# Expert phase: deeper token-gather ring, shorter output ring, and the output-slot wait recomputed to match

A Trainium2 kernel in raw Bass, reviewed for correctness before it was run.

## The reference

~~~python
import numpy as np
import jax
import jax.numpy as jnp
def _softmax(x, axis=-1):
    return jax.nn.softmax(x, axis=axis)
def _gelu(x):
    return jax.nn.gelu(x, approximate=True)
def _silu(x):
    return jax.nn.silu(x)
def _sigmoid(x):
    return jax.nn.sigmoid(x)
def _layernorm(x, axis=-1, eps=1e-05):
    m = jnp.mean(x, axis=axis, keepdims=True)
    v = jnp.var(x, axis=axis, keepdims=True)
    return (x - m) / jnp.sqrt(v + eps)
def _scatter_add(tgt, idx, src, axis=0):
    return tgt.at[idx].add(src)
def _segment_sum(src, seg, n):
    return jax.ops.segment_sum(src, seg, n)
kernel_name = 'mk_conv_attn_hybrid_d2_conv_nhwc768_r4_b21587'
def setup_inputs(seed: int=0):
    np.random.seed(seed)
    _w = jnp.asarray
    def _rec_inputs():
        import jax
        import jax.numpy as jnp
        _gk = jax.random.key(seed)
        x = -4.65e-05 + 0.9999 * jax.random.normal(jax.random.fold_in(_gk, 1), (16, 16, 16, 192), jnp.float32)
        return x
    x = _rec_inputs()
    def _L0_conv_setup():
        import jax, jax.numpy as jnp
        import numpy as np
        RATE = 0.25
        def _low_mask(w, h):
            line = int((w * h * RATE) ** 0.5 // 2)
            m = np.zeros((w, h), dtype=np.float32)
            m[w // 2 - line:w // 2 + line, h // 2 - line:h // 2 + line] = 1.0
            return jnp.asarray(m)
        def fft_low(x):
            xb = jnp.transpose(x, (0, 3, 2, 1))
            w, h = (xb.shape[-2], xb.shape[-1])
            mask = _low_mask(w, h)
            fft = jnp.fft.fftshift(jnp.fft.fft2(xb, norm='forward'), axes=(-2, -1))
            fft = fft * mask
            inv = jnp.fft.ifft2(jnp.fft.ifftshift(fft, axes=(-2, -1)), norm='forward').real
            inv = jnp.abs(inv)
            return jnp.transpose(inv, (0, 3, 2, 1))
        key = jax.random.key(seed)
        k_x, k_w1, k_b1, k_w2, k_b2 = jax.random.split(key, 5)
        B, H, W, C = (16, 16, 16, 192)
        Dh = int(C * 0.25)
        s1 = 1.0 / np.sqrt(C)
        s2 = 1.0 / np.sqrt(Dh)
        return {'x': jax.random.normal(k_x, (B, H, W, C), dtype=jnp.float32), 'W1': jax.random.uniform(k_w1, (Dh, C), jnp.float32, -s1, s1), 'b1': jax.random.uniform(k_b1, (Dh,), jnp.float32, -s1, s1), 'W2': jax.random.uniform(k_w2, (C, Dh), jnp.float32, -s2, s2), 'b2': jax.random.uniform(k_b2, (C,), jnp.float32, -s2, s2)}
    _L0_conv_all = _L0_conv_setup()
    _L0_conv_in = {k: v for k, v in _L0_conv_all.items() if k in ('W1', 'b1', 'W2', 'b2')}
    del _L0_conv_all
    def _L1_attn_setup():
        import jax, jax.numpy as jnp
        import numpy as np
        B, S, H_DIM = (8, 2048, 192)
        N_HEADS = 12
        HEAD_DIM = H_DIM // N_HEADS
        def rotate_half(x):
            x1, x2 = jnp.split(x, 2, axis=-1)
            return jnp.concatenate((-x2, x1), axis=-1)
        def rotary_emb(seq_len, dim, dtype):
            inv_freq = 1.0 / 10000.0 ** (jnp.arange(0, dim, 2, dtype=jnp.float32) / dim)
            seq = jnp.arange(seq_len, dtype=jnp.float32)
            freqs = jnp.einsum('i,j->ij', seq, inv_freq)
            emb = jnp.concatenate((freqs, freqs), axis=-1)
            return emb[None, :, None, :].astype(dtype)
        key = jax.random.key(seed)
        ks = jax.random.split(key, 7)
        sq = 1.0 / np.sqrt(H_DIM)
        return {'x': jax.random.normal(ks[0], (B, S, H_DIM), dtype=jnp.float32), 'Wq': jax.random.normal(ks[1], (H_DIM, H_DIM), dtype=jnp.float32) * sq, 'bq': jax.random.normal(ks[2], (H_DIM,), dtype=jnp.float32) * 0.02, 'Wk': jax.random.normal(ks[3], (H_DIM, HEAD_DIM), dtype=jnp.float32) * sq, 'bk': jax.random.normal(ks[4], (HEAD_DIM,), dtype=jnp.float32) * 0.02, 'Wv': jax.random.normal(ks[5], (H_DIM, HEAD_DIM), dtype=jnp.float32) * sq, 'bv': jax.random.normal(ks[6], (HEAD_DIM,), dtype=jnp.float32) * 0.02}
    _L1_attn_all = _L1_attn_setup()
    _L1_attn_in = {k: v for k, v in _L1_attn_all.items() if k in ('Wq', 'bq', 'Wk', 'bk', 'Wv', 'bv')}
    del _L1_attn_all
    def _L1_ffn_setup():
        import jax, jax.numpy as jnp
        import numpy as np
        K = 2
        key = jax.random.key(seed)
        ks = jax.random.split(key, 5)
        B, T, D, E, H = (2, 512, 192, 8, 384)
        x = jax.random.normal(ks[0], (B, T, D), dtype=jnp.float32)
        gate_w = jax.random.normal(ks[1], (E, D), dtype=jnp.float32) * (1.0 / np.sqrt(D))
        gate_bank = jax.random.normal(ks[2], (E, D, H), dtype=jnp.float32) * (1.0 / np.sqrt(D))
        up_bank = jax.random.normal(ks[3], (E, D, H), dtype=jnp.float32) * (1.0 / np.sqrt(D))
        down_bank = jax.random.normal(ks[4], (E, H, D), dtype=jnp.float32) * (1.0 / np.sqrt(H))
        return {'x': x, 'gate_w': gate_w, 'gate_bank': gate_bank, 'up_bank': up_bank, 'down_bank': down_bank}
    _L1_ffn_all = _L1_ffn_setup()
    _L1_ffn_in = {k: v for k, v in _L1_ffn_all.items() if k in ('gate_w', 'gate_bank', 'up_bank', 'down_bank')}
    del _L1_ffn_all
    return {'x': x, 'L0_conv_W1': _L0_conv_in['W1'], 'L0_conv_b1': _L0_conv_in['b1'], 'L0_conv_W2': _L0_conv_in['W2'], 'L0_conv_b2': _L0_conv_in['b2'], 'L1_attn_Wq': _L1_attn_in['Wq'], 'L1_attn_bq': _L1_attn_in['bq'], 'L1_attn_Wk': _L1_attn_in['Wk'], 'L1_attn_bk': _L1_attn_in['bk'], 'L1_attn_Wv': _L1_attn_in['Wv'], 'L1_attn_bv': _L1_attn_in['bv'], 'L1_ffn_gate_w': _L1_ffn_in['gate_w'], 'L1_ffn_gate_bank': _L1_ffn_in['gate_bank'], 'L1_ffn_up_bank': _L1_ffn_in['up_bank'], 'L1_ffn_down_bank': _L1_ffn_in['down_bank']}
def reference(x, L0_conv_W1, L0_conv_b1, L0_conv_W2, L0_conv_b2, L1_attn_Wq, L1_attn_bq, L1_attn_Wk, L1_attn_bk, L1_attn_Wv, L1_attn_bv, L1_ffn_gate_w, L1_ffn_gate_bank, L1_ffn_up_bank, L1_ffn_down_bank):
    import jax
    import jax.numpy as jnp
    def _L0_conv_ref(x, W1, b1, W2, b2):
        import jax, jax.numpy as jnp
        import numpy as np
        RATE = 0.25
        def _low_mask(w, h):
            line = int((w * h * RATE) ** 0.5 // 2)
            m = np.zeros((w, h), dtype=np.float32)
            m[w // 2 - line:w // 2 + line, h // 2 - line:h // 2 + line] = 1.0
            return jnp.asarray(m)
        def fft_low(x):
            xb = jnp.transpose(x, (0, 3, 2, 1))
            w, h = (xb.shape[-2], xb.shape[-1])
            mask = _low_mask(w, h)
            fft = jnp.fft.fftshift(jnp.fft.fft2(xb, norm='forward'), axes=(-2, -1))
            fft = fft * mask
            inv = jnp.fft.ifft2(jnp.fft.ifftshift(fft, axes=(-2, -1)), norm='forward').real
            inv = jnp.abs(inv)
            return jnp.transpose(inv, (0, 3, 2, 1))
        xs = jnp.einsum('bhwc,dc->bhwd', x, W1) + b1
        xs = jax.nn.gelu(xs, approximate=False)
        xs = fft_low(xs)
        xs = jnp.einsum('bhwd,cd->bhwc', xs, W2) + b2
        return x + xs
    def _L1_attn_ref(x, Wq, bq, Wk, bk, Wv, bv):
        import jax, jax.numpy as jnp
        import numpy as np
        B, S, H_DIM = (8, 2048, 192)
        N_HEADS = 12
        HEAD_DIM = H_DIM // N_HEADS
        def rotate_half(x):
            x1, x2 = jnp.split(x, 2, axis=-1)
            return jnp.concatenate((-x2, x1), axis=-1)
        def rotary_emb(seq_len, dim, dtype):
            inv_freq = 1.0 / 10000.0 ** (jnp.arange(0, dim, 2, dtype=jnp.float32) / dim)
            seq = jnp.arange(seq_len, dtype=jnp.float32)
            freqs = jnp.einsum('i,j->ij', seq, inv_freq)
            emb = jnp.concatenate((freqs, freqs), axis=-1)
            return emb[None, :, None, :].astype(dtype)
        b, s, _ = x.shape
        q = (x @ Wq + bq).reshape(b, s, N_HEADS, HEAD_DIM)
        k = (x @ Wk + bk).reshape(b, s, 1, HEAD_DIM)
        v = (x @ Wv + bv).reshape(b, s, 1, HEAD_DIM)
        k = jnp.broadcast_to(k, (b, s, N_HEADS, HEAD_DIM))
        v = jnp.broadcast_to(v, (b, s, N_HEADS, HEAD_DIM))
        pos = rotary_emb(s, HEAD_DIM, x.dtype)
        cos, sin = (jnp.cos(pos), jnp.sin(pos))
        q = q * cos + rotate_half(q) * sin
        k = k * cos + rotate_half(k) * sin
        scale = HEAD_DIM ** (-0.5)
        attn = jnp.einsum('bsid,bsjd->bsij', q, k) * scale
        attn = jax.nn.softmax(attn, axis=-1)
        out = jnp.einsum('bsij,bsjd->bsid', attn, v)
        return out.reshape(b, s, N_HEADS * HEAD_DIM)
    def _L1_ffn_ref(x, gate_w, gate_bank, up_bank, down_bank):
        import jax, jax.numpy as jnp
        import numpy as np
        K = 2
        logits = jnp.einsum('btd,ed->bte', x, gate_w)
        probs = jax.nn.softmax(logits, axis=-1)
        selected_probs, selected_idx = jax.lax.top_k(probs, K)
        selected_probs = selected_probs / (jnp.sum(selected_probs, axis=-1, keepdims=True) + 1e-08)
        a = jnp.einsum('btd,edh->bteh', x, gate_bank)
        u = jnp.einsum('btd,edh->bteh', x, up_bank)
        h = jax.nn.silu(a) * u
        y_all = jnp.einsum('bteh,ehd->bted', h, down_bank)
        y_sel = jnp.take_along_axis(y_all, selected_idx[..., None], axis=2)
        y = jnp.sum(y_sel * selected_probs[..., None], axis=2)
        return y
    def _gn(v, G=32, eps=1e-05):
        B_, H_, W_, C_ = v.shape
        g = v.reshape(B_, H_, W_, G, C_ // G)
        m = jnp.mean(g, axis=(1, 2, 4), keepdims=True)
        s = jnp.var(g, axis=(1, 2, 4), keepdims=True)
        return ((g - m) / jnp.sqrt(s + eps)).reshape(v.shape)
    def _ln_c(v, eps=1e-06):
        m = jnp.mean(v, axis=-1, keepdims=True)
        s = jnp.var(v, axis=-1, keepdims=True)
        return (v - m) / jnp.sqrt(s + eps)
    def _ln_t(v, eps=1e-05):
        m = jnp.mean(v, axis=-1, keepdims=True)
        s = jnp.var(v, axis=-1, keepdims=True)
        return (v - m) / jnp.sqrt(s + eps)
    def _to_tokens(v):
        B_, H_, W_, C_ = v.shape
        return v.reshape(B_, H_ * W_, C_)
    def _from_tokens(t, like):
        return t.reshape(like.shape)
    x = _L0_conv_ref(x, L0_conv_W1, L0_conv_b1, L0_conv_W2, L0_conv_b2)
    t = _to_tokens(x)
    t = t + _L1_attn_ref(_ln_t(t), L1_attn_Wq, L1_attn_bq, L1_attn_Wk, L1_attn_bk, L1_attn_Wv, L1_attn_bv)
    t = t + _L1_ffn_ref(_ln_t(t), L1_ffn_gate_w, L1_ffn_gate_bank, L1_ffn_up_bank, L1_ffn_down_bank)
    x = _from_tokens(t, x)
    return x
_drawn_inputs = setup_inputs
def setup_inputs(seed=0):
    import zlib
    import numpy as np
    out = dict(_drawn_inputs(seed))
    spreads = {}
    factors = {}
    for name, (base, spread) in spreads.items():
        noise = np.random.default_rng([zlib.crc32(name.encode()), seed]).standard_normal(out[name].shape)
        drawn = base * np.exp(spread * noise) if base else spread * noise
        out[name] = jnp.asarray(drawn.astype(out[name].dtype))
    for name, factor in factors.items():
        out[name] = (out[name] * factor).astype(out[name].dtype)
    return out
~~~

## The kernel before

This version passed the check below.

Parts that the change does not touch are left out, as marked.

~~~python
from contextlib import ExitStack
import concourse.bass as bass
from concourse import mybir
F32 = mybir.dt.float32
F32R = mybir.dt.float32r
I32 = mybir.dt.int32
ALU = mybir.AluOpType
ACT = mybir.ActivationFunctionType
AX = mybir.AxisListType
P = 128
IMAGES, SIDE, C = 16, 16, 192
SEQ = SIDE * SIDE
TOKENS = IMAGES * SEQ
DH = 48
DP = 64
CB = C - P
HEADS, HD = 12, 16
QW = C + 3 * HD
KC, VC = C, C + 2 * HD
EXPERTS, HID = 8, 384
TILES = TOKENS // P
QT = 4
QUADS = TILES // QT
HT, HR = 2, 4
LAG = 3
LAG_OUT = LAG + 1
RING = 2
XR = 12
AHEAD = XR - 2
YR = XR
SR = PADS = 4
TILES_USED = 2 * TOKENS // P + EXPERTS - 1
TILES_MAX = -(-TILES_USED // XR) * XR
GC = C + CB
ROW = GC + 8
EPS = 1e-5
SCALE = HD ** -0.5
def quad(i, s):
    return RING * i + s
def turned(i, r):
    return i + r // RING, r % RING
def made(n):
    return n + 1 + RING
def freed(n):
    return n + 1
def bcast(ap, axis, n):
    v = ap.unsqueeze(axis)
    shape = list(v.shape)
    shape[axis] = n
    return v.broadcast_to(shape)
def program(nc, x, xT, w1, w2, lowpass, wqkv, cos, sin, gate, wgu, down, tri, ident, iotas, ytab, out):
    rows = nc.dram_tensor("rows", [TOKENS + P, ROW], F32)
    x_tiles = x.rearrange("(t p) c -> p t c", p=P)
    row_tiles = rows[0:TOKENS, :].rearrange("(t p) c -> p t c", p=P)
    with ExitStack() as whole:
        def keep(name, shape, dt=F32):
            return whole.enter_context(nc.sbuf_tensor(name, shape, dt))
        wa_hi = keep("wa_hi", [P, EXPERTS, 2 * HID], F32R)
        wa_lo = keep("wa_lo", [P, EXPERTS, 2 * HID], F32R)
        wb_hi = keep("wb_hi", [P, EXPERTS, 2 * HID], F32R)
        wb_lo = keep("wb_lo", [P, EXPERTS, 2 * HID], F32R)
        wd = keep("wd", [P, EXPERTS, 3, 2, C], F32R)
        eye = keep("eye", [P, P])
        idx_map = keep("idx_map", [P, TILES_MAX, 2], I32)
        tile_exp = keep("tile_exp", [P, TILES_MAX], I32)
        switch = keep("switch", [P, TILES_MAX], I32)
        xs = keep("xs", [P, TILES, C])
        shift, rstd = keep("shift", [P, TILES]), keep("rstd", [P, TILES])
        lg = keep("lg", [P, TILES, EXPERTS])
        wqa, wqb = keep("wqa", [P, QW]), keep("wqb", [CB + 1, QW])
        ga, gb = keep("ga", [P, EXPERTS]), keep("gb", [CB, EXPERTS])
        cos_t, sin_t = keep("cos_t", [P, QT, 24]), keep("sin_t", [P, QT, 24])
        tables = [(dst[:, 2 * h:2 * h + 2, :], src.rearrange("(h p) d -> p h d", p=P))
                  for dst, src in ((cos_t, cos), (sin_t, sin)) for h in range(2)]
        later = [(wqa[:], wqkv[0:P, :]), (wqb[:], wqkv[P:C + 1, :]), (ga[:], gate[0:P, :]),
                 (gb[:], gate[P:C, :])] + tables
        down_in = whole.enter_context(nc.semaphore("down_in"))
        conv_phase(nc, xs, shift, rstd, x_tiles, xT, w1, w2, lowpass, wgu, wa_hi, wa_lo, wb_hi, wb_lo, ytab, eye, ident,
                   later, down, wd, down_in)
        attention_phase(nc, xs, shift, rstd, eye, wqa, wqb, cos_t, sin_t, ga, gb, rows, row_tiles, wd, down_in, lg, out)
        scattered = [whole.enter_context(nc.semaphore(f"scattered{s}")) for s in range(SR)]
        routing_phase(nc, lg, tri, iotas, row_tiles, idx_map, tile_exp, switch, out, scattered)
        expert_phase(nc, eye, rows, out, wa_hi, wa_lo, wb_hi, wb_lo, wd, idx_map, tile_exp, switch, scattered)
class Scope:
    def __init__(self, nc, stack, phase):
        self.nc, self.stack, self.phase = nc, stack, phase
    def sb(self, name, shape, dt=F32):
        return self.stack.enter_context(self.nc.sbuf_tensor(f"{self.phase}_{name}", shape, dt))
    def ps(self, name, shape):
        return self.stack.enter_context(self.nc.psum_tensor(f"{self.phase}_{name}", shape, F32))
    def sem(self, name):
        return self.stack.enter_context(self.nc.semaphore(f"{self.phase}_{name}"))
def conv_phase(nc, xs, shift, rstd, x_tiles, xT, w1, w2, lowpass, wgu, wa_hi, wa_lo, wb_hi, wb_lo, ytab, eye, ident,
               later, down, wd, down_in):
    with ExitStack() as stack:
        a = Scope(nc, stack, "conv")
        w1a, w1b = a.sb("w1a", [P, P]), a.sb("w1b", [CB + 1, P])
        w2s = a.sb("w2s", [P, C])
        lp = a.sb("lp", [P, 2, SEQ])
        y_bias = a.sb("y_bias", [P, 1])
        xta, xtb = a.sb("xta", [P, RING, QT * P]), a.sb("xtb", [CB + 1, RING, QT * P])
        g = a.sb("g", [P, RING, 2, 2, DP])
        g_hi, g_lo = a.sb("g_hi", [P, RING, 2, 2, DP], F32R), a.sb("g_lo", [P, RING, 2, 2, DP], F32R)
        yt = a.sb("yt", [P, RING, SEQ])
        yt_hl = a.sb("yt_hl", [P, RING, 2, SEQ], F32R)
        lp_hi, lp_lo = a.sb("lp_hi", [P, 2, SEQ], F32R), a.sb("lp_lo", [P, 2, SEQ], F32R)
        w2_hi, w2_lo = a.sb("w2_hi", [P, C], F32R), a.sb("w2_lo", [P, C], F32R)
        stage = a.sb("stage", [P, RING, 2, 2 * HID])
        stats, mv = a.sb("stats", [P, RING, QT, 6]), a.sb("mv", [P, RING, QT, 2])
        vtmp, half = a.sb("vtmp", [P, RING, QT]), a.sb("half", [P, 1])
        minus = a.sb("minus", [P, RING, QT])
        ps_w1, ps_f = a.ps("ps_w1", [P, RING, 512]), a.ps("ps_f", [P, RING, 512])
        ps_c = a.ps("ps_c", [P, RING, 2, 512])
        consts_in = a.sem("consts_in")
        xt_in = [a.sem(f"xt_in{s}") for s in range(RING)]
        x_in = [a.sem(f"x_in{s}") for s in range(RING)]
        stage_in = [a.sem(f"stage_in{s}") for s in range(RING)]
        filled = a.sem("filled")
        bias_row = a.sem("bias_row")
        w1_done, fft_done, w2_done = a.sem("w1_done"), a.sem("fft_done"), a.sem("w2_done")
        gelu_done, abs_done, hi_done = a.sem("gelu_done"), a.sem("abs_done"), a.sem("hi_done")
        added, stats_done, mv_done = a.sem("added"), a.sem("stats_done"), a.sem("mv_done")
        lo_done, eps_done, pow_done = a.sem("lo_done"), a.sem("eps_done"), a.sem("pow_done")
        mean_done, dev_done = a.sem("mean_done"), a.sem("dev_done")
        w1_in, later_in = a.sem("w1_in"), a.sem("later_in")
        const_hi_done, const_lo_done, lob_done = (a.sem(n) for n in ("const_hi_done", "const_lo_done", "lob_done"))
        g_lo_done, yt_lo_done = a.sem("g_lo_done"), a.sem("yt_lo_done")
        g_made, w2_filled, wide = a.sem("g_made"), a.sem("w2_filled"), a.sem("wide")
        pool_turn, dve_turn = a.sem("pool_turn"), a.sem("dve_turn")
        with nc.Block() as block:
            @block.sync
            def _(sp):
                sp.wait_ge(wide, 2)
                sp.dma_start(w1a[:, 0:DH], w1[0:P, :]).then_inc(w1_in, 16)
                sp.dma_start(w1b[:, 0:DH], w1[P:C + 1, :]).then_inc(w1_in, 16)
                def load(i, s):
                    q = quad(i, s)
                    sp.wait_ge(w1_done, freed(q))
                    sp.dma_start(xta[:, s, :], xT[0:P, bass.ts(q, QT * P)]).then_inc(xt_in[s], 16)
                    sp.dma_start(xtb[0:CB, s, :], xT[P:C, bass.ts(q, QT * P)]).then_inc(xt_in[s], 16)
                def load_rows(i, s):
                    at = bass.ts(quad(i, s), QT)
                    sp.dma_start(xs[:, at, :], x_tiles[:, at, :]).then_inc(x_in[s], 16)
                def load_weights(i, s):
                    q = quad(i, s)
                    sp.wait_ge(lo_done, freed(q))
                    sp.wait_ge(lob_done, freed(q))
                    sp.dma_start(stage[:, s, 0], wgu[0:P, q, :]).then_inc(stage_in[s], 16)
                    for k in range(2):
                        sp.dma_start(stage[k * CB:(k + 1) * CB, s, 1], wgu[P:C, q, :]).then_inc(stage_in[s], 16)
                load(0, 0)
                load(0, 1)
                sp.dma_start(lp[:], lowpass.rearrange("(h p) s -> p h s", p=P)).then_inc(consts_in, 16)
                sp.wait_ge(w2_filled, 1)
                sp.dma_start(w2s[0:DH + 1, :], w2).then_inc(consts_in, 16)
                sp.dma_start(w2s[DP:DP + DH + 1, :], w2).then_inc(consts_in, 16)
                sp.dma_start(y_bias[:], ytab).then_inc(consts_in, 16)
                sp.dma_start(eye[:], ident).then_inc(consts_in, 16)
                load_rows(0, 0)
                load_rows(0, 1)
                load_weights(0, 0)
                with sp.Fori(1, QUADS // RING) as i:
                    for s in range(RING):
                        load(i, s)
                        load_rows(i, s)
                        load_weights(*turned(i, s - 1))
                load_weights(QUADS // RING - 1, 1)
                for dst, src in later:
                    sp.dma_start(dst, src).then_inc(later_in, 16)
                for e in range(EXPERTS):
                    sp.dma_start(wd[:, e, :, 1, :].bitcast(F32),
                                 down[e].rearrange("(k p) c -> p k c", p=P)).then_inc(down_in, 16)
                sp.wait_ge(later_in, 16 * len(later))
            @block.tensor
            def _(pe):
                pe.sem_inc(w1_done, RING)
                pe.sem_inc(fft_done, RING)
                pe.sem_inc(w2_done, RING)
                pe.wait_ge(w1_in, 2 * 16)
                pe.wait_ge(bias_row, 1)
                def in_product(i, s):
                    q = quad(i, s)
                    pe.wait_ge(xt_in[s], 32 * i + 32)
                    pe.wait_ge(gelu_done, freed(q))
                    for t in range(QT):
                        at = ps_w1[:, s, t * P:(t + 1) * P]
                        nc.tensor.matmul(at, xta[:, s, bass.ts(t, P)], w1a[:], start=True, stop=False)
                        last = nc.tensor.matmul(at, xtb[:, s, bass.ts(t, P)], w1b[:], start=False, stop=True)
                    last.then_inc(w1_done, 1)
                def lowpass_product(i, s):
                    q = quad(i, s)
                    pe.wait_ge(g_lo_done, made(q))
                    pe.wait_ge(abs_done, freed(q))
                    for h in range(2):
                        hi, lo = (v[:, s, h].rearrange("p m d -> p (m d)") for v in (g_hi, g_lo))
                        nc.tensor.matmul(ps_f[:, s, 0:SEQ], hi, lp_hi[:, h, :], start=(h == 0), stop=False)
                        nc.tensor.matmul(ps_f[:, s, 0:SEQ], hi, lp_lo[:, h, :], start=False, stop=False)
                        last = nc.tensor.matmul(ps_f[:, s, 0:SEQ], lo, lp_hi[:, h, :], start=False, stop=(h == 1))
                    last.then_inc(fft_done, 1)
                def out_product(i, s):
                    q = quad(i, s)
                    pe.wait_ge(yt_lo_done, made(q))
                    pe.wait_ge(added, freed(q))
                    for m in range(2):
                        for h in range(2):
                            at = ps_c[:, s, m, h * C:(h + 1) * C]
                            both = yt_hl[:, s, m, bass.ts(h, P)]
                            nc.tensor.matmul(at, both, w2_hi[:], start=True, stop=False)
                            last = nc.tensor.matmul(at, both, w2_lo[:], start=False, stop=True)
                    last.then_inc(w2_done, 1)
                in_product(0, 0)
                in_product(0, 1)
                pe.wait_ge(const_lo_done, 1)
                lowpass_product(0, 0)
                with pe.Fori(1, QUADS // RING) as i:
                    in_product(i, 0)
                    lowpass_product(i - 1, 1)
                    out_product(i - 1, 0)
                    in_product(i, 1)
                    lowpass_product(i, 0)
                    out_product(i - 1, 1)
                last = QUADS // RING - 1
                lowpass_product(last, 1)
                out_product(last, 0)
                out_product(last, 1)
            @block.scalar
            def _(act):
                act.sem_inc(gelu_done, RING)
                act.sem_inc(abs_done, RING)
                act.sem_inc(hi_done, RING)
# ... lines 231 to 674 left out
def routing_phase(nc, lg, tri, iotas, row_tiles, idx_map, tile_exp, switch, out, scattered):
    E, T = EXPERTS, TILES
    with ExitStack() as stack:
# ... lines 678 to 710 left out
        with nc.Block() as block:
# ... lines 712 to 720 left out
            def _(pool):
# ... lines 722 to 724 left out
                for k in range(PADS):
                    at = TOKENS + k * P
                    nc.gpsimd.dma_start(out[at:at + P, :], zero[:]).then_inc(scattered[k], 16)
                for k in range(PADS):
                    pool.wait_ge(scattered[k], 16)
            @block.scalar
            def _(act):
# ... lines 732 to 846 left out
                ts(slot_t[:], slot_v[:], 0.0, no_row[:, 0:1], ALU.is_equal, ALU.mult)
                then(stt(out=slot_0[:], in0=slot_v[:], scalar=0.0, in1=no_place[:], op0=ALU.is_equal, op1=ALU.mult))
                stt(out=idx_map[:, :, 0], in0=slot_v[:], scalar=-1.0, in1=slot_t[:], op0=ALU.add, op1=ALU.add)
                stt(out=idx_map[:, :, 1], in0=slot_v[:], scalar=-1.0, in1=slot_0[:], op0=ALU.add, op1=ALU.add)
def expert_phase(nc, eye, rows, out, wa_hi, wa_lo, wb_hi, wb_lo, wd, idx_map, tile_exp, switch, scattered):
    with ExitStack() as stack:
        a = Scope(nc, stack, "moe")
        xt = a.sb("xt", [P, XR, ROW])
        x_hi = a.sb("x_hi", [P, RING, 2 * P], F32R)
        x_lo = a.sb("x_lo", [P, RING, P], F32R)
        sg, hid = a.sb("sg", [P, RING, HID]), a.sb("hid", [P, RING, HID])
        h_hi, h_lo = a.sb("h_hi", [P, RING, HID], F32R), a.sb("h_lo", [P, RING, HID], F32R)
        yy, y = a.sb("yy", [P, RING, 2, C]), a.sb("y", [P, YR, C])
        ps_x, ps_h = a.ps("ps_x", [P, 512]), a.ps("ps_h", [P, 512])
        ps_g, ps_u, ps_y = (a.ps(n, [P, RING, 512]) for n in ("ps_gt", "ps_u", "ps_y"))
        top, above = a.sb("top", [1, TILES_MAX, 2], I32), a.sb("above", [1, TILES_MAX], I32)
        may_meet = a.sb("may_meet", [1, TILES_MAX], I32)
        top_in, above_done, meet_done = a.sem("top_in"), a.sem("above_done"), a.sem("meet_done")
        gathered = [a.sem(f"gathered{s}") for s in range(XR)]
        clear = a.sem("clear")
        xt_done, gate_done, up_done, ht_done, y_mm = (a.sem(n) for n in ("xt_done", "gate_done", "up_done", "ht_done", "y_mm"))
        x_hi_done, x_lo_done, x_lob_done = a.sem("x_hi_done"), a.sem("x_lo_done"), a.sem("x_lob_done")
        silu_done, hid_done, weighed = a.sem("silu_done"), a.sem("hid_done"), a.sem("weighed")
        h_hi_done, h_lo_done, y_done = a.sem("h_hi_done"), a.sem("h_lo_done"), a.sem("y_done")
        N = TILES_MAX
        REST = TILES_USED - (N - XR)
        with nc.Block() as block:
            @block.gpsimd
            def _(pool):
                def gather(j):
                    slot = j % XR
                    nc.gpsimd.indirect_dma_start(
                        xt[:, slot, :], None, rows.ap(),
                        bass.IndirectOffsetOnAxis(ap=idx_map[:, j, 0:1], axis=0)).then_inc(gathered[slot], 16)
                def scatter(j):
                    pool.wait_ge(y_done, made(j))
                    pool.wait_ge(clear, j + 1)
                    nc.gpsimd.indirect_dma_start(
                        out, bass.IndirectOffsetOnAxis(ap=idx_map[:, j, 1:2], axis=0),
                        y[:, j % YR, :], None, compute_op=ALU.add).then_inc(scattered[j % SR], 16)
                for j in range(AHEAD):
                    gather(j)
                for j in range(TILES_USED):
                    scatter(j)
                    if j + AHEAD < TILES_USED:
                        gather(j + AHEAD)
            @block.tensor
            def _(pe):
                for c in (xt_done, gate_done, up_done, ht_done, y_mm):
                    pe.sem_inc(c, RING)
                def expert(i, r):
                    return pe.value_load(tile_exp[0:1, bass.ds(XR * i + r, 1)]) % EXPERTS
                def turn_x(i, r):
                    j, n, slot = XR * i + r, i + r // XR, r % XR
                    pe.wait_ge(gathered[slot], 16 * n + 16)
                    nc.tensor.transpose(ps_x[:, 0:P], xt[:, slot, 0:P], eye[:])
                    nc.tensor.transpose(ps_x[:, P:2 * P], xt[:, slot, P:GC], eye[:]).then_inc(xt_done, 1)
                def product(r, e, dst, col, done):
                    s = r % RING
                    at = dst[:, s, 0:HID]
                    w = bass.ds(col, HID)
                    hb = x_hi[:, s, P:2 * P]
                    nc.tensor.matmul(at, x_hi[:, s, 0:P], wa_hi[:, e, w], start=True, stop=False)
                    nc.tensor.matmul(at, x_hi[:, s, 0:P], wa_lo[:, e, w], start=False, stop=False)
                    nc.tensor.matmul(at, x_lo[:, s, :], wa_hi[:, e, w], start=False, stop=False)
                    nc.tensor.matmul(at, hb, wb_hi[:, e, w], start=False, stop=False)
                    nc.tensor.matmul(at, hb, wb_lo[:, e, w], start=False, stop=True).then_inc(done, 1)
                def turn_h(i, r):
                    j, s = XR * i + r, r % RING
                    pe.wait_ge(hid_done, made(j))
                    pe.wait_ge(h_lo_done, j + RING)
                    for k in range(3):
                        ins = nc.tensor.transpose(ps_h[:, bass.ts(k, P)], hid[:, s, bass.ts(k, P)], eye[:])
                    ins.then_inc(ht_done, 1)
                def down_product(r, e):
                    s = r % RING
                    both, first = ps_y[:, s, 0:2 * C], ps_y[:, s, 0:C]
                    for k in range(3):
                        hi, lo = h_hi[:, s, bass.ts(k, P)], h_lo[:, s, bass.ts(k, P)]
                        halves = wd[:, bass.ds(e, 1), k].rearrange("p e h c -> p (e h c)")
                        high = wd[:, bass.ds(e, 1), k, 0].rearrange("p e c -> p (e c)")
                        if k == 2:
                            nc.tensor.matmul(first, lo, high, start=False, stop=False)
                        ins = nc.tensor.matmul(both, hi, halves, start=(k == 0), stop=(k == 2))
                        if k < 2:
                            nc.tensor.matmul(first, lo, high, start=False, stop=False)
                    ins.then_inc(y_mm, 1)
                def gate_product(i, r, e):
                    pe.wait_ge(x_lob_done, made(XR * i + r))
                    product(r, e, ps_g, 0, gate_done)
                def up_product(r, e):
                    product(r, e, ps_u, HID, up_done)
                def steps(i, first, last, more=True):
                    e = {first: expert(i, first)}
                    for r in range(first, last):
                        gate_product(i, r, e[r])
                        if more or r + 1 < last:
                            turn_x(i, r + 1)
                        turn_h(i, r - 1)
                        up_product(r, e[r])
                        if r - 2 < first:
                            e[r - 2] = expert(i, r - 2)
                        if r + 1 < last:
                            e[r + 1] = expert(i, r + 1)
                        down_product(r - 2, e[r - 2])
                    return e
                turn_x(0, 0)
                for r in range(2):
                    e = expert(0, r)
                    gate_product(0, r, e)
                    turn_x(0, r + 1)
                    if r:
                        turn_h(0, r - 1)
                    up_product(r, e)
                with pe.Fori(0, N // XR - 1) as i:
                    steps(i, 2, XR + 2)
                n = N // XR - 1
                e = steps(n, 2, REST, more=False)
                turn_h(n, REST - 1)
                down_product(REST - 2, e[REST - 2])
                pe.wait_ge(h_lo_done, made(TILES_USED - 1))
                down_product(REST - 1, e[REST - 1])
            @block.scalar
            def _(act):
                for c in (x_hi_done, silu_done, h_hi_done, weighed):
                    act.sem_inc(c, RING)
                def x_high(i, r):
                    j, s = XR * i + r, r % RING
                    act.wait_ge(xt_done, made(j))
                    nc.scalar.activation(x_hi[:, s, :], ps_x[:, 0:2 * P], ACT.Copy).then_inc(x_hi_done, 1)
                def silu(i, r):
                    j, s = XR * i + r, r % RING
                    act.wait_ge(gate_done, made(j))
                    nc.scalar.activation(sg[:, s, :], ps_g[:, s, 0:HID], ACT.Silu).then_inc(silu_done, 1)
                def h_high(i, r):
                    j, s = XR * i + r, r % RING
                    act.wait_ge(ht_done, made(j))
                    nc.scalar.activation(h_hi[:, s, :], ps_h[:, 0:HID], ACT.Copy).then_inc(h_hi_done, 1)
                def weigh(i, r):
                    j, slot, s = XR * i + r, r % XR, r % RING
                    e = act.value_load(tile_exp[0:1, bass.ds(j, 1)]) % EXPERTS
                    act.wait_ge(y_mm, made(j))
                    nc.scalar.activation(yy[:, s].rearrange("p h c -> p (h c)"), ps_y[:, s, 0:2 * C], ACT.Copy,
                                         scale=xt[:, slot, bass.ds(GC + e, 1)]).then_inc(weighed, 1)
                x_high(0, 0)
                x_high(0, 1)
                silu(0, 0)
                x_high(0, 2)
                h_high(0, 0)
                silu(0, 1)
                for r in range(2, XR + 2):
                    x_high(0, r + 1)
                    h_high(0, r - 1)
                    silu(0, r)
                    weigh(0, r - 2)
                with act.Fori(1, N // XR - 1) as i:
                    for r in range(2, XR + 2):
                        x_high(i, r + 1)
                        h_high(i, r - 1)
                        silu(i, r)
                        weigh(i, r - 2)
                n = N // XR - 1
                for r in range(2, REST + 2):
                    if r + 1 < REST:
                        x_high(n, r + 1)
                    if r - 1 < REST:
                        h_high(n, r - 1)
                    if r < REST:
                        silu(n, r)
                    weigh(n, r - 2)
            @block.vector
            def _(dve):
                for c in (x_lo_done, x_lob_done, hid_done, h_lo_done, y_done):
                    dve.sem_inc(c, RING)
                dve.wait_ge(top_in, 16)
                nc.vector.tensor_tensor(above[:, 1:TILES_MAX], top[:, 1:TILES_MAX, 1],
                                        idx_map[0:1, 0:TILES_MAX - 1, 1], ALU.is_ge).then_inc(above_done, 1)
                dve.wait_ge(above_done, 1)
                nc.vector.tensor_tensor(may_meet[:, 1:TILES_MAX], above[:, 1:TILES_MAX],
                                        switch[0:1, 1:TILES_MAX], ALU.mult).then_inc(meet_done, 1)
                def x_low(i, r):
                    j, s = XR * i + r, r % RING
                    dve.wait_ge(x_hi_done, made(j))
                    nc.vector.tensor_tensor(x_lo[:, s, :], ps_x[:, 0:P], x_hi[:, s, 0:P].bitcast(F32),
                                            ALU.subtract).then_inc(x_lo_done, 1)
                    b = x_hi[CB:P, s, P:2 * P]
                    nc.vector.tensor_tensor(b, ps_x[CB:P, P:2 * P], b.bitcast(F32), ALU.subtract).then_inc(x_lob_done, 1)
                def hidden(i, r):
                    j, s = XR * i + r, r % RING
                    dve.wait_ge(silu_done, made(j))
                    dve.wait_ge(up_done, made(j))
                    nc.vector.tensor_tensor(hid[:, s, :], ps_u[:, s, 0:HID], sg[:, s, :], ALU.mult).then_inc(hid_done, 1)
                def h_low(i, r):
                    j, s = XR * i + r, r % RING
                    dve.wait_ge(h_hi_done, made(j))
                    nc.vector.tensor_tensor(h_lo[:, s, :], ps_h[:, 0:HID], h_hi[:, s, :].bitcast(F32),
                                            ALU.subtract).then_inc(h_lo_done, 1)
                def add_parts(i, r, wait=True):
                    j, s = XR * i + r, r % RING
                    if wait:
                        dve.wait_ge(scattered[r % SR], 16 * (XR // SR * i + (r - YR) // SR) + 32)
                    dve.wait_ge(weighed, made(j))
                    nc.vector.tensor_tensor(y[:, r % YR, :], yy[:, s, 0], yy[:, s, 1], ALU.add).then_inc(y_done, 1)
                x_low(0, 0)
                x_low(0, 1)
                hidden(0, 0)
                x_low(0, 2)
                h_low(0, 0)
                hidden(0, 1)
                for r in range(2, XR + 2):
                    x_low(0, r + 1)
                    h_low(0, r - 1)
                    hidden(0, r)
                    add_parts(0, r - 2, wait=r - 2 >= YR)
                with dve.Fori(1, N // XR - 1) as i:
                    for r in range(2, XR + 2):
                        x_low(i, r + 1)
                        h_low(i, r - 1)
                        hidden(i, r)
                        add_parts(i, r - 2)
                n = N // XR - 1
                for r in range(2, REST + 2):
                    if r + 1 < REST:
                        x_low(n, r + 1)
                    if r - 1 < REST:
                        h_low(n, r - 1)
                    if r < REST:
                        hidden(n, r)
                    add_parts(n, r - 2)
            @block.sync
            def _(sp):
                def landed(j):
                    sp.wait_ge(scattered[j % SR], 16 * (j // SR) + 32)
                def landed_if_switched(j):
                    moved = sp.value_load(may_meet[0:1, j + 1:j + 2], min_val=0, max_val=16)
                    sp.wait_ge(scattered[j % SR], moved + 16 * (j // SR) + 16)
                sp.dma_start(top[:], idx_map[P - 1:P, :, :]).then_inc(top_in, 16)
                sp.sem_inc(clear, 1)
                sp.wait_ge(meet_done, 1)
                for j in range(1, TILES_USED):
                    if j > 1:
                        landed(j - 2)
                    landed_if_switched(j - 1)
                    sp.sem_inc(clear, 1)
                for j in range(TILES_USED - SR, TILES_USED):
                    landed(j)
def kernel(**inputs):
    import numpy as np
    import concourse.bacc as bacc
    from concourse import mybir as mb
    from concourse.bass_utils import run_bass_kernel_spmd as run
    f = np.float32
    get = {k: np.asarray(v) for k, v in inputs.items()}
    x = get["x"].reshape(TOKENS, C)
    line = int((SIDE * SIDE * 0.25) ** 0.5 // 2)
    mask = np.zeros((SIDE, SIDE))
    mask[SIDE // 2 - line:SIDE // 2 + line, SIDE // 2 - line:SIDE // 2 + line] = 1.0
    unit = np.eye(SEQ).reshape(SEQ, SIDE, SIDE)
    spec = np.fft.fftshift(np.fft.fft2(unit, norm="forward"), axes=(-2, -1)) * mask
    low = np.fft.ifft2(np.fft.ifftshift(spec, axes=(-2, -1)), norm="forward").real.reshape(SEQ, SEQ)
    inv = (1.0 / 10000.0 ** (np.arange(0, HD, 2, dtype=f) / f(HD))).astype(f)
    ang = np.arange(SEQ, dtype=f)[:, None] * inv[None, :]
    cos, sin = np.cos(ang).astype(f), np.sin(ang).astype(f)
    rep = lambda v: np.ascontiguousarray(np.broadcast_to(v.astype(f).reshape(1, -1), (P, v.size)))
    p = np.arange(P)
    token = (p[:, None] + P * np.arange(TILES)[None, :] + 1).astype(f)
    iotas = [
        rep(np.arange(P)),
        rep(np.tile(EXPERTS - np.arange(EXPERTS), TILES)),
        rep(np.tile((np.arange(TILES) > 0), EXPERTS)),
        np.stack([token, token], 1),
        (TOKENS + 1 + p[:, None]).astype(f),
        (TOKENS + 1 + P * (np.arange(TILES_MAX) % PADS)[None, :] + p[:, None]).astype(f),
    ]
    ytab = np.zeros((P, 1), f)
    ytab[[DH, DP + DH]] = 1.0
    rows = lambda *v: np.ascontiguousarray(np.concatenate(v, 0))
    wk, bk = get["L1_attn_Wk"], get["L1_attn_bk"]
    wqkv = rows(np.concatenate([get["L1_attn_Wq"], wk, wk, get["L1_attn_Wv"]], 1),
                np.concatenate([get["L1_attn_bq"], bk, bk, get["L1_attn_bv"]])[None, :])
    arrays = {
        "x": np.ascontiguousarray(x),
        "xT": np.ascontiguousarray(x.T),
        "w1": rows(get["L0_conv_W1"].T, get["L0_conv_b1"][None, :]),
        "w2": rows(get["L0_conv_W2"].T, get["L0_conv_b2"][None, :]),
        "lowpass": low.astype(f),
        "wqkv": wqkv,
        "cos": np.concatenate([cos, cos, cos], 1),
        "sin": np.concatenate([-sin, sin, -sin], 1),
        "gate": np.ascontiguousarray(get["L1_ffn_gate_w"].T),
        "wgu": np.ascontiguousarray(np.concatenate([get["L1_ffn_gate_bank"], get["L1_ffn_up_bank"]], 2).transpose(1, 0, 2)),
        "down": np.ascontiguousarray(get["L1_ffn_down_bank"]),
        "tri": np.triu(np.ones((P, P), f), 1),
        "ident": np.eye(P, dtype=f),
        **{f"iota{k}": v for k, v in enumerate(iotas)},
        "ytab": ytab,
    }
    nc = bacc.Bacc("TRN2", target_bir_lowering=False, num_devices=1)
    ap = {k: nc.dram_tensor(f"in_{k}", v.shape, mb.dt.from_np(v.dtype), kind="ExternalInput").ap()
          for k, v in arrays.items()}
    out = nc.dram_tensor("out_0", (TOKENS + PADS * P, C), mb.dt.float32, kind="ExternalOutput").ap()
    tables = [ap.pop(f"iota{k}") for k in range(len(iotas))]
    program(nc, **ap, iotas=tables, out=out)
    r = run(nc, [{f"in_{k}": v for k, v in arrays.items()}], core_ids=[0])
    return r.results[0]["out_0"][0:TOKENS].reshape(get["x"].shape)
~~~

## The change

The change deepens the gather ring of the expert phase from 12 to 18 slots, so that 16 gathers can run ahead of the compute and each unrolled trip covers 18 tiles. The output ring `y` no longer shares that depth: it drops to `XR // 2` = 9 slots, which pays for part of the extra SBUF. Because a slot of `y` is now used again nine tiles later, the wait in `add_parts` is rewritten in terms of `r - YR`.

~~~diff
--- before.py
+++ after.py
@@ -24,11 +24,11 @@
 HT, HR = 2, 4
 LAG = 3
 LAG_OUT = LAG + 1
 RING = 2
-XR = 12
+XR = 18
 AHEAD = XR - 2
-YR = XR
+YR = XR // 2
 SR = PADS = 4
 TILES_USED = 2 * TOKENS // P + EXPERTS - 1
 TILES_MAX = -(-TILES_USED // XR) * XR
 GC = C + CB
@@ -1043,9 +1043,9 @@
                                             ALU.subtract).then_inc(h_lo_done, 1)
                 def add_parts(i, r, wait=True):
                     j, s = XR * i + r, r % RING
                     if wait:
-                        dve.wait_ge(scattered[r % SR], 16 * (XR // SR * i + (r - YR) // SR) + 32)
+                        dve.wait_ge(scattered[(r - YR) % SR], 16 * (XR * i + r - YR) // SR + 32)
                     dve.wait_ge(weighed, made(j))
                     nc.vector.tensor_tensor(y[:, r % YR, :], yy[:, s, 0], yy[:, s, 1], ALU.add).then_inc(y_done, 1)
                 x_low(0, 0)
                 x_low(0, 1)
~~~

## The check

The check is the build for the chip, then a run in the instruction-level simulator with its race detector on. The run must end, and the outputs must be finite and agree with the reference within bounds. The ways it can end:

A. it passes
B. a data race: two accesses to the same memory (SBUF, PSUM or DRAM) that nothing orders, a PSUM bank conflict among them
C. a semaphore race: a wait that different increments can meet, or an increment or clear that is not ordered with a wait and can change what the wait sees
D. deadlock or hang: instructions wait on each other for ever, whether the build finds the cycle, the simulator stops, or the run times out
E. NaN or inf turns up in an output or on the way
F. wrong values: finite, but they differ from the reference by more than the check allows
G. a read of memory that was never written or still holds another tile's data, or an access out of bounds
H. the build refuses the kernel: no space, an operand or instruction that the hardware rules do not allow, or a check of the builder such as low-precision accumulation
I. the chip stops the program with an error

## The review, before the run

**Shapes and trip counts.** TILES_USED = 64 + 7 = 71 and TILES_MAX = 4 × 18 = 72, as before, so the routing tables keep their shape. REST becomes 71 − 54 = 17. PE runs `Fori(0, 3)` and then a tail. ACT and DVE run trip 0 unrolled, `Fori(1, 3)`, then a tail at n = 3. The hand-over lines up: trip 2 turns x for j = 36 + 20 = 56, which is tile 2 of the tail. 18 is even, so `s = r % RING` still equals j % 2. 18 is a multiple of 9, so `r % YR` in `add_parts` equals `j % YR` in `scatter`.

**SBUF.** The kept tensors take 165,440 B per partition. The expert scope takes 45,504 B, with `xt` at 19,008 and `y` at 6,912. The total of 210,944 B is under the about 208 KiB that the Trainium skill's SBUF page calls usable on trn2. It fits with about 2 KB to spare.

**xt ring.** `gather(j + 16)` refills the slot of tile j − 2. It follows `pool.wait_ge(y_done, made(j))`, which follows weigh(j) and therefore weigh(j − 2) and its transposes. Safe, as before.

**Least trusted place: the wait in `add_parts`.** Let m = j − 9 be the scatter that last read the slot. Two things look wrong.
- 18 % 4 = 2, so `scattered[(r - YR) % SR]` is not scatter m's semaphore on odd trips. It is two away.
- `16 * (...) // SR` groups as `(16 * m) // 4`, so the target is 4m + 32 rather than 16·(m // 4) + 32.

Each semaphore starts at 16 from the pad stores, and scatter q raises its own to 16·(q // 4) + 32. So the wait is met by the scatter q on the named semaphore with q // 4 = ceil(m / 4).
- Trip 0: m = 0 waits for 32 on semaphore 0, q = 0. m = 1 waits for 36 on semaphore 1, q = 5. m = 8 gives q = 8. So q is m or m + 4.
- Trip 1: r = 0, m = 9, semaphore 3 ≥ 68, q = 15. r = 1, m = 10, semaphore 0 ≥ 72, q = 12. r = 3, m = 12, semaphore 2 ≥ 80, q = 14. So q is m + 6 or m + 2.
- Trip 2: 18·2 is a multiple of 4, so the semaphore is right again and q is m or m + 4. The tail behaves like trip 1; its last tile, j = 70, waits for q = 67.

**Does q cover m?** Scatter q waits on `clear >= q + 1`. SP gives that increment only after `landed(q - 2)` and, in order, every earlier one. On odd trips q ≥ m + 2, so scatter m has landed before scatter q is issued. The path is scatter m, `landed(m)`, `clear`, scatter q, DVE wait. The write into `y` is ordered after the read, although the named semaphore is the wrong one.

**Can it hang?** q ≤ m + 6 = j − 3. Scatter j − 3 needs only `y_done` from tiles already added and earlier landings, and the gathers in Pool's queue have no waits of their own. There is no cycle.

**Semaphore ordering.** Targets such as 36 or 68 fall inside a DMA's 16 increments. Scatters on one semaphore are four tiles apart and each waits for the earlier to land, so only one DMA can cross the target. A partial count is enough here, because the order needed comes from the issue of scatter q. A detector that objects to fractional DMA counts is the remaining risk.

**Builder.** The loop now applies `//` to a loop-variable expression. The code shows `-` on loop variables (`i - 1`) and `%` on loaded values, so `//` by 4 is probably accepted. The six extra `gathered` semaphores stay within the 256 on the core, of which some are reserved.

**PSUM, numerics, uninitialised reads.** The matmul chains, banks and dtypes are untouched, and each slot of `xt` and `y` is written before it is read.

The wait is badly expressed, but on every trip it waits for enough and never for too much.

Chances: A 66%, B 9%, C 10%, D 5%, E 1%, F 2%, G 1%, H 5%, I 1%.

Forecast: A.

## The result

The version failed with a semaphore race.

~~~text
SemaphoreRace: DVE (I-7064) waits for semaphore $172 scattered1 >= 36, which can be met by Pool (I-2679) (incremented it to 32), Pool (I-2711) (incremented it to 48) and also by Pool (I-2679) (incremented it to 32), Pool (I-2711) (incremented it to 48), Pool (I-2743) (incremented it to 64): on hardware the wait may pass after either.
~~~

## The repair

A later version passed the same check. Against the failing version:

~~~diff
--- before.py
+++ after.py
@@ -19,19 +19,19 @@
 KC, VC = C, C + 2 * HD
 EXPERTS, HID = 8, 384
 TILES = TOKENS // P
 QT = 4
 QUADS = TILES // QT
 HT, HR = 2, 4
 LAG = 3
 LAG_OUT = LAG + 1
 RING = 2
-XR = 18
+XR = 24
 AHEAD = XR - 2
 YR = XR // 2
 SR = PADS = 4
 TILES_USED = 2 * TOKENS // P + EXPERTS - 1
 TILES_MAX = -(-TILES_USED // XR) * XR
 GC = C + CB
 ROW = GC + 8
 EPS = 1e-5
 SCALE = HD ** -0.5
@@ -58,32 +58,35 @@
         wa_hi = keep("wa_hi", [P, EXPERTS, 2 * HID], F32R)
         wa_lo = keep("wa_lo", [P, EXPERTS, 2 * HID], F32R)
         wb_hi = keep("wb_hi", [P, EXPERTS, 2 * HID], F32R)
         wb_lo = keep("wb_lo", [P, EXPERTS, 2 * HID], F32R)
         wd = keep("wd", [P, EXPERTS, 3, 2, C], F32R)
         eye = keep("eye", [P, P])
         idx_map = keep("idx_map", [P, TILES_MAX, 2], I32)
         tile_exp = keep("tile_exp", [P, TILES_MAX], I32)
         switch = keep("switch", [P, TILES_MAX], I32)
-        xs = keep("xs", [P, TILES, C])
-        shift, rstd = keep("shift", [P, TILES]), keep("rstd", [P, TILES])
         lg = keep("lg", [P, TILES, EXPERTS])
-        wqa, wqb = keep("wqa", [P, QW]), keep("wqb", [CB + 1, QW])
-        ga, gb = keep("ga", [P, EXPERTS]), keep("gb", [CB, EXPERTS])
-        cos_t, sin_t = keep("cos_t", [P, QT, 24]), keep("sin_t", [P, QT, 24])
-        tables = [(dst[:, 2 * h:2 * h + 2, :], src.rearrange("(h p) d -> p h d", p=P))
-                  for dst, src in ((cos_t, cos), (sin_t, sin)) for h in range(2)]
-        later = [(wqa[:], wqkv[0:P, :]), (wqb[:], wqkv[P:C + 1, :]), (ga[:], gate[0:P, :]),
-                 (gb[:], gate[P:C, :])] + tables
-        down_in = whole.enter_context(nc.semaphore("down_in"))
-        conv_phase(nc, xs, shift, rstd, x_tiles, xT, w1, w2, lowpass, wgu, wa_hi, wa_lo, wb_hi, wb_lo, ytab, eye, ident,
-                   later, down, wd, down_in)
-        attention_phase(nc, xs, shift, rstd, eye, wqa, wqb, cos_t, sin_t, ga, gb, rows, row_tiles, wd, down_in, lg, out)
+        with ExitStack() as middle:
+            def hold(name, shape, dt=F32):
+                return middle.enter_context(nc.sbuf_tensor(name, shape, dt))
+            xs = hold("xs", [P, TILES, C])
+            shift, rstd = hold("shift", [P, TILES]), hold("rstd", [P, TILES])
+            wqa, wqb = hold("wqa", [P, QW]), hold("wqb", [CB + 1, QW])
+            ga, gb = hold("ga", [P, EXPERTS]), hold("gb", [CB, EXPERTS])
+            cos_t, sin_t = hold("cos_t", [P, QT, 24]), hold("sin_t", [P, QT, 24])
+            tables = [(dst[:, 2 * h:2 * h + 2, :], src.rearrange("(h p) d -> p h d", p=P))
+                      for dst, src in ((cos_t, cos), (sin_t, sin)) for h in range(2)]
+            later = [(wqa[:], wqkv[0:P, :]), (wqb[:], wqkv[P:C + 1, :]), (ga[:], gate[0:P, :]),
+                     (gb[:], gate[P:C, :])] + tables
+            down_in = middle.enter_context(nc.semaphore("down_in"))
+            conv_phase(nc, xs, shift, rstd, x_tiles, xT, w1, w2, lowpass, wgu, wa_hi, wa_lo, wb_hi, wb_lo, ytab, eye, ident,
+                       later, down, wd, down_in)
+            attention_phase(nc, xs, shift, rstd, eye, wqa, wqb, cos_t, sin_t, ga, gb, rows, row_tiles, wd, down_in, lg, out)
         scattered = [whole.enter_context(nc.semaphore(f"scattered{s}")) for s in range(SR)]
         routing_phase(nc, lg, tri, iotas, row_tiles, idx_map, tile_exp, switch, out, scattered)
         expert_phase(nc, eye, rows, out, wa_hi, wa_lo, wb_hi, wb_lo, wd, idx_map, tile_exp, switch, scattered)
 class Scope:
     def __init__(self, nc, stack, phase):
         self.nc, self.stack, self.phase = nc, stack, phase
     def sb(self, name, shape, dt=F32):
         return self.stack.enter_context(self.nc.sbuf_tensor(f"{self.phase}_{name}", shape, dt))
     def ps(self, name, shape):
@@ -1038,19 +1041,19 @@
                     nc.vector.tensor_tensor(hid[:, s, :], ps_u[:, s, 0:HID], sg[:, s, :], ALU.mult).then_inc(hid_done, 1)
                 def h_low(i, r):
                     j, s = XR * i + r, r % RING
                     dve.wait_ge(h_hi_done, made(j))
                     nc.vector.tensor_tensor(h_lo[:, s, :], ps_h[:, 0:HID], h_hi[:, s, :].bitcast(F32),
                                             ALU.subtract).then_inc(h_lo_done, 1)
                 def add_parts(i, r, wait=True):
                     j, s = XR * i + r, r % RING
                     if wait:
-                        dve.wait_ge(scattered[(r - YR) % SR], 16 * (XR * i + r - YR) // SR + 32)
+                        dve.wait_ge(scattered[r % SR], 16 * (XR // SR * i + (r - YR) // SR) + 32)
                     dve.wait_ge(weighed, made(j))
                     nc.vector.tensor_tensor(y[:, r % YR, :], yy[:, s, 0], yy[:, s, 1], ALU.add).then_inc(y_done, 1)
                 x_low(0, 0)
                 x_low(0, 1)
                 hidden(0, 0)
                 x_low(0, 2)
                 h_low(0, 0)
                 hidden(0, 1)
                 for r in range(2, XR + 2):
~~~

## Which parts matter

Each of these was run through the same check:

- only the part of the repair at lines 28 to 28 (from `XR = 18`) of the failing version: was refused by the build ("AssertionError: ran out of SBUF while allocating tensor moe_y (dt.float32[128, 12, 192]); need 9216B, have 3616B (base=225728, top=229344) /   line 1149, in kernel: program(nc, **ap, iotas=tables, out=out) /   line 83, in program: expert_phase(nc, eye, rows, out, wa_hi, wa_lo, wb_hi, wb_lo, wd, idx_map, tile_exp, switch, scattered)")
- only the part of the repair at lines 67 to 80 (from `xs = keep("xs", [P, TILES, C])`) of the failing version: failed with a semaphore race, as before
- only the part of the repair at lines 1047 to 1047 (from `dve.wait_ge(scattered[(r - YR) % SR], 16 * (XR * i + r - YR) // SR + 3`) of the failing version: failed with a data race ("RaceCondition: Single-core race (core 0) / WRITE(moe_y) without proper synchronization with prior op READ(moe_y) that updates scattered2 to 64, but this WRITE only waited on scattered2 >= 48. The prior op is SDMA packets on SWDGE queue 0 (qPoolDynamic) engines 0,1,2,3,4,5,6,7,8,9,10,11,12,13,14,15 (#40 on engine 0). / Prior Instruction I-2751 :  PL DMACopy out=[dt.float32@out_0_set:[[192, 4608], [1, 192]]] in=[dt.float32@moe_y_set+192:[[1728, 128], [1, 192]], dt.int32@idx_map_set+21:[[144, 128], [1, 1]], R[Pool_last_index_2749]] queue=qPoolDynamic mode=C")
- the repair without its part at lines 28 to 28 (from `XR = 18`) of the failing version: failed with a data race ("RaceCondition: Single-core race (core 0) / WRITE(moe_y) without proper synchronization with prior op READ(moe_y) that updates scattered2 to 64, but this WRITE only waited on scattered2 >= 48. The prior op is SDMA packets on SWDGE queue 0 (qPoolDynamic) engines 0,1,2,3,4,5,6,7,8,9,10,11,12,13,14,15 (#40 on engine 0). / Prior Instruction I-2751 :  PL DMACopy out=[dt.float32@out_0_set:[[192, 4608], [1, 192]]] in=[dt.float32@moe_y_set+192:[[1728, 128], [1, 192]], dt.int32@idx_map_set+21:[[144, 128], [1, 1]], R[Pool_last_index_2749]] queue=qPoolDynamic mode=C")
- the repair without its part at lines 67 to 80 (from `xs = keep("xs", [P, TILES, C])`) of the failing version: was refused by the build ("AssertionError: ran out of SBUF while allocating tensor moe_y (dt.float32[128, 12, 192]); need 9216B, have 3616B (base=225728, top=229344) /   line 1149, in kernel: program(nc, **ap, iotas=tables, out=out) /   line 83, in program: expert_phase(nc, eye, rows, out, wa_hi, wa_lo, wb_hi, wb_lo, wd, idx_map, tile_exp, switch, scattered)")
- the repair without its part at lines 1047 to 1047 (from `dve.wait_ge(scattered[(r - YR) % SR], 16 * (XR * i + r - YR) // SR + 3`) of the failing version: failed with a semaphore race, as before

## Why

The fault is the target of the rewritten wait in `add_parts`:

`dve.wait_ge(scattered[(r - YR) % SR], 16 * (XR * i + r - YR) // SR + 32)`

`*` and `//` group from the left, so with m = XR·i + r − YR the target is (16·m) // 4 + 32 = 4m + 32. A scatter adds 16 when it completes. Each semaphore stands at 16 after the pad stores, so scatter q completes it at 16·(q // 4) + 32: 32, 48, 64 and so on. The target 4m + 32 is one of those values only when m is a multiple of 4.

**The message, counted out.** 4m + 32 = 36 only for m = 1, which is `add_parts(0, 10)`, j = 10, on `scattered[1]`. Scatter 1 brings that semaphore to 32, scatter 5 to 48 and scatter 9 to 64. These are the values the tool gives for I-2679, I-2711 and I-2743. Scatter 9 needs `y_done` from j = 9, whose add DVE has already issued, and a `clear` that rests on scatters no later than 8, so it can be out while DVE stands at this wait. The value 36 belongs to no completed scatter; it falls a quarter of the way through the increments of scatter 5. The tool lists two possible sets, with and without scatter 9. The preceding wait, j = 9 with m = 0, asks for 32 and is not named.

**The ring sizes.** The old formula, `scattered[r % SR], 16 * (XR // SR * i + (r - YR) // SR) + 32`, needs XR and YR to be multiples of SR = 4. With 18 and 9 it names the wrong semaphore on every wait, and after trip 0 some waits have the wrong count too. The run that restored only this line shows the wrong semaphore. The prior read is scatter 10: `idx_map_set+21` is 2·10 + 1, and `moe_y_set+192` is slot 10 % 9 = 1. The next write of slot 1 is j = 19, that is i = 1, r = 1. It waits for `scattered[1]` at 16·(4 − 2) + 32 = 64, which is scatter 9. DVE's last wait on `scattered[2]` was at j = 14, for 48, while scatter 10 completes it at 64. The tool reports that gap.

**The repair.** Three pieces work together, and no one of them passes alone.
- The restored wait line removes the fractional target. Without it the semaphore race stays, even with XR = 24.
- `XR = 24`, with YR = 12, makes that line correct: 24 / 4 = 6 and 12 / 4 = 3, so r % 4 = m % 4 and 6i + (r − 12) // 4 = m // 4. Each wait then names exactly the scatter that last read the slot. Without this piece the data race appears.
- The `middle` scope makes room, by freeing `xs` and other tensors of the first two phases before routing. Without it the build stops at `moe_y`: "need 9216B, have 3616B". Alone it leaves the semaphore race as it was.

So the wait line cures the reported fault, the ring sizes make that line valid, and the scope pays for the ring sizes.

**Not settled.** The tool's exact rule is not printed. Waits on whole counts passed before and after, which fits a rule against targets between completions. No run shows whether the failing version would also have a data race once this check is past. By the code, each wait needs either the whole of scatter m or a scatter that `clear` orders after scatter m, but that chain was not run by itself. Whether the odd-trip waits, which use another tile's semaphore, would be accepted with whole counts is also not run.

## On a chip

By reading the code, probably no harm in this version: a fractional target passes only once some increments of a scatter q have arrived, and q is issued only after `landed` and `clear` have seen scatter m finish, so `y` is free. The Trainium skill's DMA page says that only the full 16 means the data has landed, so a fractional wait by itself does not prove that the scatter it counts has finished; for those waits the safety rests on the SP chain. No chip run is shown.

## The review in hindsight

The review found the cause and chose another letter. It worked out the grouping as "the target is 4m + 32", wrote down "m = 1 waits for 36 on semaphore 1, q = 5", and said that such targets "fall inside a DMA's 16 increments". That is the wait the tool names, and its I-2711, incremented to 48, is scatter 5.

The step that misled the forecast is "A partial count is enough here, because the order needed comes from the issue of scatter q." That argues about the data in `y`, where by the code it holds. The check also judges each wait by itself: which increments can meet it. The review put this aside as "A detector that objects to fractional DMA counts is the remaining risk" and gave C 10%.

The code offered a contrast: every other printed wait on `scattered`, after the pad stores, in `landed`, in `landed_if_switched` (when `moved` is 0 or 16) and in the old `add_parts`, asks for a whole multiple of 16. One changed line that leaves that pattern, with a semaphore admitted to be the wrong one on odd trips, deserved the forecast. Its space count held: the build got past allocation.

## What to carry to other kernels

When a wait on a DMA semaphore is rewritten, put in the first few tile numbers and check that every target is the starting value plus a whole number of 16s; `16 * m // 4` is not `16 * (m // 4)`. When a ring or unroll depth changes, check that it is still a multiple of the number of semaphores it rotates over, or an index made from `r` alone can name another tile's semaphore. A proof that the data is ordered by some other chain does not make an ambiguous wait acceptable to a semaphore check.
